# A change to a kernel

A Trainium2 kernel in raw Bass. Each change is traced through the code before it is run; then its result is given, and at the end why.

## The inputs

The reference program's inputs, by name, type and shape:

~~~text
L0_attn_x: float32 [16, 512, 128]
L0_attn_Wq: float32 [16, 64, 128]
L0_attn_bq: float32 [16, 64]
L0_attn_Wk: float32 [16, 64, 128]
L0_attn_bk: float32 [16, 64]
L0_attn_Wv: float32 [16, 64, 128]
L0_attn_bv: float32 [16, 64]
L0_attn_proj: float32 [1024, 128]
L0_ffn_W: float32 [128, 128]
L0_ffn_Wp: float32 [32, 128]
L0_ffn_bp: float32 [32]
L0_ffn_sim: float32 [32, 4]
L0_ffn_temp: float32 [1]
L0_ffn_Wd0: float32 [1, 128]
L0_ffn_Wu0: float32 [128, 1]
L0_ffn_Wd1: float32 [2, 128]
L0_ffn_Wu1: float32 [128, 2]
L0_ffn_Wd2: float32 [4, 128]
L0_ffn_Wu2: float32 [128, 4]
L0_ffn_Wd3: float32 [8, 128]
L0_ffn_Wu3: float32 [128, 8]
~~~

## The kernel

This version passes the check below. Parts that the changes do not touch are left out, as marked.

~~~python
from contextlib import ExitStack
import concourse.bass as bass
from concourse import mybir
F32 = mybir.dt.float32
F32R = mybir.dt.float32r
ALU = mybir.AluOpType
ACT = mybir.ActivationFunctionType
AX_X = mybir.AxisListType.X
P = 128
NBATCH, S, E = 16, 512, 128
H, DH = 16, 64
NPAIR = H // 2
NBLK = S // P
RANKS = (1, 2, 4, 8)
NEXP = len(RANKS)
RSUM = sum(RANKS)
PROJ = 32
NRD = PROJ + RSUM
RPAD = 48
PARTS, PART = 3, 32
LN_EPS = 1e-5
CLAMP_MAX = 4.605170185988092
L2_EPS = 1e-12
INV_SCALE = 1.0 / DH ** 0.5
MASKED = -1e30
HUGE = 3e38
UNITS = NPAIR * NBLK
OCT = 8
NOCT = H // OCT
OCT_PAIRS = OCT // 2
OCT_STEPS = OCT_PAIRS * NBLK
ROWS = S // H
LAG_T = 3
LAG_PV = (8, 10)
LAG_Z = (9, 11)
LAG_OUT = ((27, 31, 35, 39), (25, 27, 31, 35))
NROT = 4
JOBS = {}
LEAD = {"k": NBLK, "q": NBLK + 1}
# ... lines 40 to 42 left out
JOBS[6] = ("router", 0)
JOBS[25] = ("xt", 0)
JOBS[26] = ("gated", 0)
V_STEPS = (29, 30, 1, 5, 9, 13, 17, 21)
for _n, _s in enumerate(V_STEPS):
    JOBS[_s] = ("v", _n)
AHEAD = (25, 27, 28, 29, 30, 31)
KEY_STEPS = sorted(_s for _s in JOBS if JOBS[_s][0] == "k")
HI_KINDS = ("q", "k", "xt")
STEP_ROUTER, STEP_GATED = 6, 26
STEP_EVAC, STEP_BASE, STEP_OUT, STEP_FINAL, STEP_LORA = 20, 23, 22, 23, 29
STEPS_STATS, STEP_AGGR, STEP_VAR = (15, 19), 20, 21
STEP_PRODUCTS, STEP_UNORM, STEP_EXPERTS = 8, 12, 17
R_CHAIN = 20
R_FIRST = 23
def bank_of(s):
    return s % 2
def count_jobs(s, kinds=None):
    jobs = [j for j in JOBS if bank_of(j) == bank_of(s) and (kinds is None or JOBS[j][0] in kinds)]
    return len([j for j in jobs if j in AHEAD]) + len([j for j in jobs if j <= s]), len(jobs)
class Counts:
    def __init__(self, eng, b):
        self.eng, self.b, self.base = eng, b, {}
    def at(self, per_batch, k):
        if isinstance(self.b, int):
            return self.b * per_batch + k
        if per_batch not in self.base:
            self.base[per_batch] = self.eng.snap(self.b * per_batch)
        return self.base[per_batch] + k if k else self.base[per_batch]
    def fixed(self, value):
        if not isinstance(value, int):
            self.eng.compute_val(value)
        return value
    def head(self, s, h):
        return self.at(2 * UNITS, 2 * s + h + 1)
    def unit(self, s):
        return self.at(UNITS, s + 1)
    def values(self, p, h):
        return self.at(H, 2 * p + h + 1)
    def oct(self, o):
        return self.at(NOCT, o + 1)
    def job(self, s, back=0):
        n, per_batch = count_jobs(s)
        return self.at(per_batch, n - back * per_batch)
    def hi(self, s, back=0):
        n, per_batch = count_jobs(s, HI_KINDS)
        return self.at(per_batch, n - back * per_batch)
def due(s, lag, every, first, tail):
    n, rest = divmod(s - lag, every)
    return None if rest or (first and n < 0) or (tail and n >= 0) else n
def wait(eng, semaphore, value):
    if not isinstance(value, int) or value > 0:
        eng.wait_ge(semaphore, value)
def own(h):
    return slice(DH * h, DH * h + DH)
def other(h):
    return own(1 - h)
def width(s):
    return P * (s % NBLK + 1)
def build(nc, x, Wq, bq, Wk, bk, Wv, bv, proj, W, Wp, bp, sim, temp, Wd, Wu, out):
    with ExitStack() as ctx:
        def sb(name, shape, dt=F32):
            return ctx.enter_context(nc.sbuf_tensor(name, shape, dt))
        def psum(name):
            return ctx.enter_context(nc.psum_tensor(name, [P, S], F32))
        def sem(name):
            return ctx.enter_context(nc.semaphore(name))
        scores = [psum(f"scores{h}") for h in range(2)]
        ptp = [psum(f"ptp{h}") for h in range(2)]
        zp = psum("zp")
        outp = psum("outp")
        jobp = [psum(f"jobp{n}") for n in range(2)]
        weight_banks = [*scores, *ptp, zp, outp]
        w_hi = [sb(f"w_hi{n}", [P, H * DH], F32R) for n in range(3)]
        w_lo = [sb(f"w_lo{n}", [P, H * DH], F32R) for n in range(3)]
        projs = sb("projs", [P, NPAIR, E])
        proj_hi = sb("proj_hi", [P, NPAIR, E], F32R)
        proj_lo = sb("proj_lo", [P, NPAIR, E], F32R)
        small_in = sb("small_in", [P, 3, P])
        bqk_in = sb("bqk_in", [2 * NPAIR, P])
        wt_hi = sb("wt_hi", [P, E], F32R)
        wt_lo = sb("wt_lo", [P, E], F32R)
        wrd = sb("wrd", [P, NRD])
        up_parts = sb("up_parts", [P, PARTS, PART], F32R)
        wut = sb("wut", [PARTS * PART, E], F32R)
        bqk = sb("bqk", [P, 2 * NPAIR])
        bv_b = sb("bv_b", [P, H * DH])
        bv8 = sb("bv8", [P, H * DH])
        bp_b = sb("bp_b", [P, PROJ])
        sim_b = sb("sim_b", [P, PROJ, NEXP])
        sim_sq = sb("sim_sq", [P, PROJ, NEXP])
        sim_unit = sb("sim_unit", [P, NEXP, PROJ])
        simn = sb("simn", [P, NEXP, PROJ])
        sim_norm = sb("sim_norm", [P, 4, NEXP])
        temp_b = sb("temp_b", [P, 1])
        temp_c = sb("temp_c", [P, 1])
        gate_scale = sb("gate_scale", [P, 1])
        ident = sb("ident", [P, P])
        mask = sb("mask", [P, S])
# ... lines 142 to 145 left out
        eps = sb("eps", [P, NBLK])
        var_eps = sb("var_eps", [P, NBLK])
        rstd = sb("rstd", [P, NBLK])
        xc = sb("xc", [P, NBLK, E])
        xn = sb("xn", [P, NBLK, E])
        xt = sb("xt", [P, S])
        xt_hi = sb("xt_hi", [P, S], F32R)
        xt_lo = sb("xt_lo", [P, S], F32R)
        xres = sb("xres", [P, NBLK, E])
        osb = sb("osb", [P, NBLK, E])
        q_parts = sb("q_parts", [P, 2, 2, S], F32R)
        k_twice = sb("k_twice", [P, 2, 2, S], F32R)
        k_hi = sb("k_hi", [P, 2, S], F32R)
        k_lo = sb("k_lo", [P, 2, S], F32R)
        v_sb = sb("v_sb", [P, NBLK, H * DH])
        sm = sb("sm", [P, 2, 2, S])
        nmax = sb("nmax", [P, NROT, 2])
        den = sb("den", [P, NROT, 2])
        rden = sb("rden", [P, NROT, 2])
        prob = sb("prob", [P, NROT, 2, S])
        pt = sb("pt", [P, 2, 2, NBLK, S])
        w_in = [pt[:, n // 2, n % 2, 0:2, :].rearrange("p a (c e) -> p (a c) e", e=E) for n in range(3)]
        z_hi = sb("z_hi", [P, 2, NPAIR, OCT, ROWS], F32R)
        z_lo = sb("z_lo", [P, 2, NPAIR, OCT, ROWS], F32R)
        y_t = sb("y_t", [P, S])
        u = sb("u", [P, NBLK, PROJ])
        dn = sb("dn", [P, NBLK, RSUM])
        usq = sb("usq", [P, NBLK, PROJ])
        unorm = sb("unorm", [P, 4, NBLK])
        uprod = sb("uprod", [P, NBLK, NEXP, PROJ])
        lg = sb("lg", [P, 7, NBLK, NEXP])
        row = sb("row", [P, 5, NBLK])
        gated = sb("gated", [P, NBLK, RSUM])
        gated_parts = sb("gated_parts", [P, NBLK, PARTS, PART], F32R)
        gated_t = sb("gated_t", [PARTS * PART, S], F32R)
        w_loaded = [sem(f"w_loaded{n}") for n in range(3)]
        bqk_loaded = sem("bqk_loaded")
        proj_loaded = sem("proj_loaded")
        proj_split = sem("proj_split")
        bv_loaded = sem("bv_loaded")
        sim_loaded = sem("sim_loaded")
        small_loaded = sem("small_loaded")
        xin_loaded = sem("xin_loaded")
        xres_loaded = sem("xres_loaded")
        out_stored = sem("out_stored")
        zeroed = sem("zeroed")
        k_copied = sem("k_copied")
        consts_ready = sem("consts_ready")
        wbank_ready = sem("wbank_ready")
        w_hi_ready = sem("w_hi_ready")
        w_lo_ready = sem("w_lo_ready")
        up_ready = sem("up_ready")
        bqk_bank_ready = sem("bqk_bank_ready")
        bqk_ready = sem("bqk_ready")
        small_bank_ready = sem("small_bank_ready")
        small_ready = sem("small_ready")
        setup_chain = sem("setup_chain")
        simsq_ready = sem("simsq_ready")
        simnorm_ready = sem("simnorm_ready")
# ... lines 205 to 226 left out
        job_hi = [sem(f"job_hi{n}") for n in range(2)]
        job_done = [sem(f"job_done{n}") for n in range(2)]
# ... lines 229 to 236 left out
        def z_views(p, h):
            half = zp[:, S // 2 * h:S // 2 * (h + 1)].rearrange("p (r c) -> p c r", c=NPAIR)
            o, head = p // OCT_PAIRS % 2, 2 * (p % OCT_PAIRS) + h
            return z_hi[:, o, :, head, :], half, z_lo[:, o, :, head, :]
        block = ctx.enter_context(nc.Block())
        n_small = 3 + 2 * NEXP
        @block.sync
        def _(sp):
            def tok(t):
                return t.rearrange("(n p) e -> p n e", p=P)
            sp.dma_start(xin[:], tok(x[0])).then_inc(xin_loaded, 16)
            def load_weights(n, w):
                sp.dma_start(w_in[n], w.rearrange("(c a) d e -> (a d) c e", a=2)).then_inc(w_loaded[n], 16)
            load_weights(0, Wq)
            for n, t in enumerate((bq, bk)):
                sp.dma_start(bqk_in[NPAIR * n:NPAIR * (n + 1), :],
                             t.rearrange("(c a) d -> c (a d)", a=2)).then_inc(bqk_loaded, 16)
            load_weights(1, Wk)
            sp.dma_start(sim_b[:].rearrange("p a b -> p (a b)"),
                         sim.rearrange("a b -> (a b)").partition_broadcast(P)).then_inc(sim_loaded, 16)
            sp.dma_start(temp_b[:], temp.partition_broadcast(P)).then_inc(sim_loaded, 16)
            load_weights(2, Wv)
            sp.dma_start(bv_b[:], bv.rearrange("h d -> (h d)").partition_broadcast(P)).then_inc(bv_loaded, 16)
            sp.dma_start(small_in[:, 0, :], W).then_inc(small_loaded, 16)
            sp.dma_start(small_in[0:PROJ, 1, :], Wp).then_inc(small_loaded, 16)
            r0 = 0
            for n, r in enumerate(RANKS):
                sp.dma_start(small_in[PROJ + r0:PROJ + r0 + r, 1, :], Wd[n]).then_inc(small_loaded, 16)
                sp.dma_start(small_in[:, 2, r0:r0 + r], Wu[n]).then_inc(small_loaded, 16)
                r0 += r
            sp.dma_start(bp_b[:], bp.partition_broadcast(P)).then_inc(small_loaded, 16)
            sp.dma_start(projs[:], proj.rearrange("(c p) e -> p c e", p=P)).then_inc(proj_loaded, 16)
            def rows(t, b):
                if isinstance(b, int):
                    return tok(t[b])
                return t[bass.ds(b, 1), :, :].rearrange("o (n p) e -> p (o n) e", p=P)
            def copy_keys(c, s):
                n = JOBS[s][1]
                sp.wait_ge(job_hi[bank_of(s)], c.hi(s))
                for h in range(2):
                    for half in (own(h), other(h)):
                        sp.dma_start(k_twice[half, h, n % 2, :].bitcast(F32),
                                     k_hi[own(h), n % 2, :].bitcast(F32)).then_inc(k_copied, 16)
            def batch(b):
                c = Counts(sp, b)
                first, last = b == 0 if isinstance(b, int) else False, b is last_batch
                if not last:
                    sp.wait_ge(xn_ready, c.at(1, 1))
                    sp.dma_start(xin[:], rows(x, b + 1)).then_inc(xin_loaded, 16)
                for s in KEY_STEPS:
                    if s < STEP_FINAL:
                        copy_keys(c, s)
                if not first:
                    sp.wait_ge(final_ready, c.at(1, 0))
                    sp.dma_start(rows(out, b - 1), osb[:]).then_inc(out_stored, 16)
                    sp.wait_ge(out_stored, c.at(16, 0))
                sp.dma_start(xres[:], rows(x, b)).then_inc(xres_loaded, 16)
                for s in KEY_STEPS:
                    if s >= STEP_FINAL and not (last and s in AHEAD):
                        copy_keys(c, s)
            last_batch = NBATCH - 1
            copy_keys(Counts(sp, -1), KEY_STEPS[-1])
            batch(0)
            with sp.Fori(1, last_batch) as b:
                batch(b)
            batch(last_batch)
            sp.wait_ge(final_ready, NBATCH)
            sp.dma_start(tok(out[last_batch]), osb[:]).then_inc(out_stored, 16)
            sp.wait_ge(out_stored, 16 * NBATCH)
        @block.gpsimd
        def _(pool):
            nc.gpsimd.memset(ident[:], 0.0).then_inc(zeroed, 1)
            nc.gpsimd.memset(mask[:], 0.0).then_inc(zeroed, 1)
            nc.gpsimd.memset(power[:, 0, :], -0.5).then_inc(zeroed, 1)
            nc.gpsimd.memset(power[:, 1, :], 0.5).then_inc(zeroed, 1)
            nc.gpsimd.memset(gated_parts[:].bitcast(F32), 0.0).then_inc(zeroed, 1)
            nc.gpsimd.memset(up_parts[:].bitcast(F32), 0.0).then_inc(zeroed, 1)
            pool.wait_ge(zeroed, 6)
            nc.gpsimd.affine_select(out=ident[:], in_=ident[:], compare_op=ALU.not_equal, fill=1.0,
                                    base=0, pattern=[[-1, P]], channel_multiplier=1).then_inc(consts_ready, 1)
            for odd in range(2):
                pool.wait_ge(consts_ready, 1 + odd)
                diagonal = mask[64 * odd:64 * odd + 64, S - P:S]
                nc.gpsimd.affine_select(out=diagonal, in_=diagonal, compare_op=ALU.is_ge, fill=MASKED,
                                        base=odd, pattern=[[-1, P]], channel_multiplier=2).then_inc(consts_ready, 1)
            def layernorm(c):
                pool.wait_ge(var_ready, c.at(1, 2))
                nc.gpsimd.tensor_tensor(rstd[:], var_eps[:], power[:, 0, :], ALU.pow).then_inc(rstd_ready, 1)
                nc.gpsimd.tensor_tensor(xc[:], xin[:], meanvar[:, :, 0:1].to_broadcast([P, NBLK, E]), ALU.subtract)\
                    .then_inc(ln_centred, 1)
                pool.wait_ge(ln_centred, c.at(1, 2))
                pool.wait_ge(rstd_ready, c.at(1, 2))
                nc.gpsimd.tensor_tensor(xn[:], xc[:], rstd[:].unsqueeze(2).to_broadcast([P, NBLK, E]), ALU.mult)\
                    .then_inc(xn_ready, 1)
            pool.wait_ge(consts_ready, 3)
            layernorm(Counts(pool, -1))
            pool.wait_ge(proj_loaded, 16)
            nc.gpsimd.tensor_copy(proj_hi[:], projs[:]).then_inc(proj_split, 1)
            pool.wait_ge(proj_split, 1)
            nc.gpsimd.tensor_tensor(proj_lo[:], projs[:], proj_hi[:].bitcast(F32), ALU.subtract).then_inc(proj_split, 1)
            pool.wait_ge(simsq_ready, 1)
            nc.gpsimd.tensor_tensor(sim_norm[:, 1, :], sim_norm[:, 0, :], power[:, 1, 0:NEXP], ALU.pow)\
                .then_inc(simnorm_ready, 1)
            def normalise(c, s):
                pool.wait_ge(r_ready, c.unit(s))
                for h in range(2):
                    part = prob[:, s % NROT, h, 0:width(s)]
                    scale = rden[:, s % NROT, h:h + 1].to_broadcast([P, width(s)])
                    nc.gpsimd.tensor_tensor(part, part, scale, ALU.mult).then_inc(pn_ready, 1)
            def batch(b, last):
                c = Counts(pool, b)
                for s in range(UNITS):
                    if s == STEP_UNORM:
                        pool.wait_ge(unorm_ready, c.at(1, 1))
                        nc.gpsimd.tensor_tensor(unorm[:, 1, :], unorm[:, 0, :], power[:, 1, :], ALU.pow)\
                            .then_inc(unorm_root, 1)
                    if s == STEP_PRODUCTS:
                        pool.wait_ge(simn_ready, 1)
                        pool.wait_ge(job_done[bank_of(STEP_ROUTER)], c.job(STEP_ROUTER))
                        nc.gpsimd.tensor_tensor(usq[:], u[:], u[:], ALU.mult)
                        nc.gpsimd.tensor_tensor(uprod[:], u[:].unsqueeze(2).to_broadcast([P, NBLK, NEXP, PROJ]),
                                                simn[:].unsqueeze(1).to_broadcast([P, NBLK, NEXP, PROJ]), ALU.mult)\
                            .then_inc(products_ready, 1)
                    normalise(c, s)
                    if s == STEP_VAR and not last:
                        layernorm(c)
# ... lines 363 to 367 left out
        def _(act):
            def weights(n):
                for bank in (2 * n, 2 * n + 1):
                    act.wait_ge(wbank_ready, bank + 1)
                    nc.scalar.activation(w_hi[n][:, S * (bank % 2):S * (bank % 2) + S], weight_banks[bank][:], ACT.Copy)\
                        .then_inc(w_hi_ready, 1)
            def job(c, s, back=0):
                kind, n = JOBS[s]
                bank = bank_of(s)
                if kind not in HI_KINDS:
                    return
                act.wait_ge(job_ready[bank], c.job(s, back))
                if kind == "xt":
                    nc.scalar.activation(xt_hi[:], jobp[bank][:], ACT.Copy)
                    nc.scalar.activation(xt[:], jobp[bank][:], ACT.Copy).then_inc(job_hi[bank], 1)
                elif kind == "k":
                    nc.scalar.activation(k_hi[:, n % 2, :], jobp[bank][:], ACT.Identity,
                                         bias=bqk[:, NPAIR + n:NPAIR + n + 1]).then_inc(job_hi[bank], 1)
                else:
                    for h in range(2):
                        done = nc.scalar.activation(q_parts[own(h), h, n % 2, :], jobp[bank][own(h), :],
                                                    ACT.Identity, bias=bqk[own(h), n:n + 1])
                    done.then_inc(job_hi[bank], 1)
            def evacuate_z(c, p, h):
                act.wait_ge(pv_ready, c.values(p, h))
                if p % OCT_PAIRS == 0 and h == 0:
                    wait(act, o_ready, c.oct(p // OCT_PAIRS - 2))
                nc.scalar.activation(*z_views(p, h)[0:2], ACT.Copy).then_inc(z_hi_ready, 1)
            def evacuate_sum(c):
                act.wait_ge(o_ready, c.at(NOCT, 0))
                nc.scalar.activation(y_t[:], outp[:], ACT.Copy).then_inc(y_copied, 1)
            def exponentials(c, s):
                for h in range(2):
                    act.wait_ge(sm_ready, c.head(s, h))
                    wait(act, t_ready, c.head(s - NROT, h))
                    nc.scalar.activation(prob[:, s % NROT, h, 0:width(s)], sm[:, s % 2, h, 0:width(s)], ACT.Exp,
                                         bias=nmax[:, s % NROT, h:h + 1], scale=-1.0,
                                         accum_out=den[:, s % NROT, h:h + 1]).then_inc(p_ready, 1)
            def evacuate_pt(c, s):
                act.wait_ge(t_ready, c.head(s, 0))
                i, p = s % NBLK, s // NBLK
                if i == 0:
                    wait(act, pv_ready, c.values(p - 2, 0))
                src = ptp[0][:, 0:width(s)].rearrange("p (j q) -> p j q", q=P)
                nc.scalar.activation(pt[:, p % 2, 0, 0:i + 1, P * i:P * i + P], src, ACT.Copy)\
                    .then_inc(pt_ready[0], 1)
            weights(0)
            weights(1)
            act.wait_ge(bqk_ready, 1)
            for s in AHEAD:
                job(Counts(act, -1), s)
                if JOBS[s][0] == "xt":
                    weights(2)
                if JOBS[s][0] == "k":
# ... lines 422 to 443 left out
            def batch(b, first, last):
                c = Counts(act, b)
                for s in range(UNITS):
                    step(c, s, first, last)
# ... lines 448 to 450 left out
            batch(NBATCH - 1, False, True)
            c = Counts(act, NBATCH)
            for s in range(STEP_EVAC + 1):
                step(c, s, tail=True)
        @block.vector
        def _(dve):
            def statistics(c, half):
                dve.wait_ge(xin_loaded, c.at(16, 32))
                for n in range(2 * half, 2 * half + 2):
                    last = nc.vector.bn_stats(stats[:, n, :], xin[:, n, :])
                if half == 1:
                    last.then_inc(ln_chain, 1)
            def aggregates(c):
                dve.wait_ge(ln_chain, c.at(2, 3))
                nc.vector.memset(eps[:], LN_EPS)
                for n in range(NBLK):
                    last = nc.vector.bn_aggr(meanvar[:, n, :], stats[:, n, :])
                last.then_inc(ln_chain, 1)
            def variances(c):
                dve.wait_ge(ln_chain, c.at(2, 4))
                nc.vector.tensor_tensor(var_eps[:], meanvar[:, :, 1], eps[:], ALU.add).then_inc(var_ready, 1)
            def job(c, s, back=0):
                kind, n = JOBS[s]
                bank = bank_of(s)
                src = jobp[bank]
                if kind in HI_KINDS:
                    dve.wait_ge(job_hi[bank], c.hi(s, back))
                else:
                    dve.wait_ge(job_ready[bank], c.job(s, back))
                if kind == "k":
                    done = nc.vector.scalar_tensor_tensor(
                        out=k_lo[:, n % 2, :], in0=src[:], scalar=bqk[:, NPAIR + n:NPAIR + n + 1],
                        in1=k_hi[:, n % 2, :].bitcast(F32), op0=ALU.add, op1=ALU.subtract)
                elif kind == "q":
                    for h in range(2):
                        done = nc.vector.scalar_tensor_tensor(
                            out=q_parts[other(h), h, n % 2, :], in0=src[own(h), :], scalar=bqk[own(h), n:n + 1],
                            in1=q_parts[own(h), h, n % 2, :].bitcast(F32), op0=ALU.add, op1=ALU.subtract)
                elif kind == "xt":
                    done = nc.vector.tensor_tensor(xt_lo[:], src[:], xt_hi[:].bitcast(F32), ALU.subtract)
                elif kind == "v":
                    cols = slice(S * (n // NBLK), S * (n // NBLK) + S)
                    done = nc.vector.scalar_tensor_tensor(
                        out=v_sb[:, n % NBLK, cols], in0=src[:], scalar=INV_SCALE, in1=bv8[:, cols],
                        op0=ALU.mult, op1=ALU.add)
                elif kind == "router":
                    rd = src[:, 0:NBLK * RPAD].rearrange("p (n r) -> p n r", r=RPAD)
                    nc.vector.tensor_tensor(u[:], rd[:, :, 0:PROJ],
                                            bp_b[:].unsqueeze(1).to_broadcast([P, NBLK, PROJ]), ALU.add)
                    done = nc.vector.tensor_copy(dn[:], rd[:, :, PROJ:NRD])
                else:
                    done = nc.vector.tensor_copy(gated_t[:], src[0:PARTS * PART, :])
                done.then_inc(job_done[bank], 1)
            before = Counts(dve, -1)
            for half in range(2):
                statistics(before, half)
            aggregates(before)
            variances(before)
            links = [0]
            def link(ins):
                links[0] += 1
                ins.then_inc(setup_chain, 1)
                dve.wait_ge(setup_chain, links[0])
            def weights(n):
                for bank in (2 * n, 2 * n + 1):
                    dve.wait_ge(w_hi_ready, bank + 1)
                    cols = slice(S * (bank % 2), S * (bank % 2) + S)
                    nc.vector.tensor_tensor(w_lo[n][:, cols], weight_banks[bank][:], w_hi[n][:, cols].bitcast(F32),
                                            ALU.subtract).then_inc(w_lo_ready, 1)
            weights(0)
            dve.wait_ge(bqk_bank_ready, 1)
            nc.vector.tensor_copy(bqk[:], jobp[0][:, 0:2 * NPAIR]).then_inc(bqk_ready, 1)
            weights(1)
            for s in AHEAD:
                job(before, s)
                if JOBS[s][0] == "xt":
                    weights(2)
                    dve.wait_ge(sim_loaded, 32)
                    nc.vector.tensor_scalar(temp_c[:], temp_b[:], CLAMP_MAX, None, ALU.min).then_inc(temp_ready, 1)
                if JOBS[s][0] == "k":
                    dve.wait_ge(bv_loaded, 16)
                    link(nc.vector.tensor_scalar(bv8[:], bv_b[:], INV_SCALE, None, ALU.mult))
            dve.wait_ge(small_loaded, 16 * n_small)
            up = small_in[:, 2, 0:RSUM]
            nc.vector.tensor_copy(up_parts[:, 0, 0:RSUM], up)
            link(nc.vector.tensor_copy(up_parts[:, 1, 0:RSUM], up))
            nc.vector.tensor_tensor(up_parts[:, 2, 0:RSUM], up, up_parts[:, 0, 0:RSUM].bitcast(F32), ALU.subtract)\
                .then_inc(up_ready, 1)
            link(nc.vector.tensor_tensor(sim_sq[:], sim_b[:], sim_b[:], ALU.mult))
            nc.vector.tensor_reduce(sim_norm[:, 0, :], sim_sq[:].rearrange("p a b -> p b a"), AX_X, ALU.add)\
                .then_inc(simsq_ready, 1)
            def rest():
                dve.wait_ge(small_bank_ready, 1)
                link(nc.vector.tensor_copy(wt_hi[:], zp[:, 0:P]))
                nc.vector.tensor_tensor(wt_lo[:], zp[:, 0:P], wt_hi[:].bitcast(F32), ALU.subtract).then_inc(small_ready, 1)
                nc.vector.tensor_copy(wrd[:], zp[:, P:P + NRD]).then_inc(small_ready, 1)
                nc.vector.tensor_copy(wut[:], zp[0:PARTS * PART, 2 * P:3 * P]).then_inc(small_ready, 1)
                dve.wait_ge(simnorm_ready, 1)
                link(nc.vector.tensor_scalar(sim_norm[:, 2, :], sim_norm[:, 1, :], L2_EPS, None, ALU.max))
                link(nc.vector.reciprocal(sim_norm[:, 3, :], sim_norm[:, 2, :]))
                link(nc.vector.tensor_tensor(sim_unit[:], sim_b[:].rearrange("p a b -> p b a"),
                                             sim_norm[:, 3, :].unsqueeze(2).to_broadcast([P, NEXP, PROJ]), ALU.mult))
                dve.wait_ge(gate_scale_ready, 1)
                nc.vector.tensor_scalar(simn[:], sim_unit[:], gate_scale[:, 0:1], None, ALU.mult).then_inc(simn_ready, 1)
            def reciprocals(c, s):
                dve.wait_ge(p_ready, c.head(s, 1))
                nc.vector.reciprocal(rden[:, s % NROT, :], den[:, s % NROT, :]).then_inc(r_ready, 1)
            def maximum(c, s):
                cols = width(s)
                for h in range(2):
                    scored, read = c.fixed(c.head(s, h)), c.fixed(c.head(s - 2, h))
                    dve.wait_ge(consts_ready, 3)
                    dve.wait_ge(s_ready, scored)
                    wait(dve, p_ready, read)
                    nc.vector.tensor_tensor_reduce(
                        out=sm[:, s % 2, h, 0:cols], in0=scores[h][:, 0:cols], in1=mask[:, S - cols:S],
                        scale=-INV_SCALE, scalar=HUGE, op0=ALU.add, op1=ALU.min,
                        accum_out=nmax[:, s % NROT, h:h + 1]).then_inc(sm_ready, 1)
            def evacuate_pt(c, s):
                dve.wait_ge(t_ready, c.head(s, 1))
                i, p = s % NBLK, s // NBLK
                if i == 0:
                    wait(dve, pv_ready, c.values(p - 2, 1))
                src = ptp[1][:, 0:width(s)].rearrange("p (j q) -> p j q", q=P)
                nc.vector.tensor_copy(pt[:, p % 2, 1, 0:i + 1, P * i:P * i + P], src).then_inc(pt_ready[1], 1)
            def low_z(c, p, h):
                dve.wait_ge(z_hi_ready, c.values(p, h))
                high, half, low = z_views(p, h)
                nc.vector.tensor_tensor(low, half, high.bitcast(F32), ALU.subtract).then_inc(z_ready, 1)
            def final(c):
                dve.wait_ge(y_ready, c.at(1, 0))
                dve.wait_ge(xres_loaded, c.at(16, 0))
                nc.vector.tensor_tensor(osb[:].rearrange("p n e -> p (n e)"), jobp[bank_of(STEP_OUT)][:],
                                        xres[:].rearrange("p n e -> p (n e)"), ALU.add).then_inc(final_ready, 1)
            def router(c, t):
                def prior(n):
                    dve.wait_ge(r_chain, c.at(R_CHAIN, n))
                def over_experts(m):
                    return m.unsqueeze(2).to_broadcast([P, NBLK, NEXP])
# ... lines 590 to 592 left out
                if t == 0:
                    dve.wait_ge(products_ready, c.at(1, 1))
                    nc.vector.tensor_reduce(unorm[:, 0, :], usq[:], AX_X, ALU.add).then_inc(unorm_ready, 1)
                    nc.vector.tensor_reduce(lg[:, 0, :, :], uprod[:], AX_X, ALU.add).then_inc(r_chain, 1)
                if t == 4:
                    dve.wait_ge(unorm_root, c.at(1, 1))
                    nc.vector.tensor_scalar(unorm[:, 2, :], unorm[:, 1, :], L2_EPS, None, ALU.max).then_inc(r_chain, 1)
                if t == 5:
                    prior(2)
# ... lines 602 to 613 left out
                if t == 13:
                    dve.wait_ge(lg_exp, c.at(1, 1))
                    nc.vector.tensor_reduce(row[:, 1, :], exps, AX_X, ALU.add).then_inc(r_chain, 1)
                if t == 14:
                    prior(6)
                    nc.vector.reciprocal(row[:, 2, :], row[:, 1, :]).then_inc(r_chain, 1)
                if t == 15:
                    prior(7)
                    nc.vector.tensor_tensor(weights, exps, over_experts(row[:, 2, :]), ALU.mult).then_inc(r_chain, 1)
                if t == 16:
                    prior(8)
# ... lines 625 to 639 left out
                if t == 25:
                    prior(17)
                    nc.vector.tensor_tensor(routed, weights, chosen, ALU.mult).then_inc(r_chain, 1)
                if t == 26:
                    prior(18)
# ... lines 645 to 688 left out
            def batch(b, first, last):
                c = Counts(dve, b)
                for s in range(UNITS):
                    step(c, s, first, last)
                    if first and s == 1:
                        rest()
# ... lines 695 to 702 left out
        def _(pe):
            def job(c, s):
                kind, n = JOBS[s]
                bank = bank_of(s)
                dst = jobp[bank]
                if s == STEP_OUT + 2:
                    wait(pe, final_ready, c.at(1, 0))
                wait(pe, job_done[bank], c.job(s) - 1)
                if kind in ("q", "k"):
                    w = 0 if kind == "q" else 1
                    cols = slice(P * n, P * n + P)
                    for a, m in ((w_hi, xt_hi), (w_hi, xt_lo), (w_lo, xt_hi)):
                        tokens = m[:].rearrange("p (i q t) -> p i t q", q=P // 2, t=2) if kind == "q" else m[:]
                        done = nc.tensor.matmul(dst[:], a[w][:, cols], tokens, start=a is w_hi and m is xt_hi,
                                                stop=a is w_lo)
                elif kind == "v":
                    cols, keys = slice(S * (n // NBLK), S * (n // NBLK) + S), slice(P * (n % NBLK), P * (n % NBLK) + P)
                    for a, m in ((xt_hi, w_hi), (xt_hi, w_lo), (xt_lo, w_hi)):
                        done = nc.tensor.matmul(dst[:], a[:, keys], m[2][:, cols], start=a is xt_hi and m is w_hi,
                                                stop=a is xt_lo)
                elif kind == "xt":
                    pe.wait_ge(xn_ready, c.at(1, 2))
                    for i in range(NBLK):
                        done = nc.tensor.transpose(dst[:, P * i:P * i + P], xn[:, i, :], ident[:])
                elif kind == "router":
                    pe.wait_ge(small_ready, 3)
                    for i in range(NBLK):
                        done = nc.tensor.matmul(dst[:, RPAD * i:RPAD * i + NRD], xt[:, P * i:P * i + P], wrd[:],
                                                start=True, stop=True)
                else:
                    pe.wait_ge(gated_ready, c.at(1, 1))
                    for i in range(NBLK):
                        done = nc.tensor.transpose(dst[0:PARTS * PART, P * i:P * i + P],
                                                   gated_parts[:, i, :, :].rearrange("p a b -> p (a b)").bitcast(F32),
                                                   ident[:])
                done.then_inc(job_ready[bank], 1)
            def weights(n):
                pe.wait_ge(w_loaded[n], 16)
                for bank in (2 * n, 2 * n + 1):
                    for j in range(4):
                        last = nc.tensor.transpose(weight_banks[bank][:, P * j:P * j + P],
                                                   w_in[n][:, 4 * (bank % 2) + j, :], ident[:])
                    last.then_inc(wbank_ready, 1)
            pe.wait_ge(consts_ready, 1)
            weights(0)
            pe.wait_ge(bqk_loaded, 32)
            nc.tensor.transpose(jobp[0][:, 0:2 * NPAIR], bqk_in[:], ident[0:2 * NPAIR, 0:2 * NPAIR])\
                .then_inc(bqk_bank_ready, 1)
            weights(1)
            for s in AHEAD:
                kind = JOBS[s][0]
                if kind == "q":
                    pe.wait_ge(w_lo_ready, 2)
                if kind == "k":
                    pe.wait_ge(w_lo_ready, 4)
                    pe.wait_ge(bqk_ready, 1)
                if kind == "v":
                    pe.wait_ge(w_lo_ready, 6)
                job(Counts(pe, -1), s)
                if kind == "xt":
                    weights(2)
            def rest():
                pe.wait_ge(small_loaded, 16 * n_small)
                nc.tensor.transpose(zp[:, 0:P], small_in[:, 0, :], ident[:])
                nc.tensor.transpose(zp[:, P:P + NRD], small_in[0:NRD, 1, :], ident[0:NRD, 0:NRD])
                pe.wait_ge(up_ready, 1)
                nc.tensor.transpose(zp[0:PARTS * PART, 2 * P:3 * P],
                                    up_parts[:].rearrange("p a b -> p (a b)").bitcast(F32), ident[:])\
                    .then_inc(small_bank_ready, 1)
            def score(c, s):
                i, p = s % NBLK, s // NBLK
                if i == 0:
                    for ahead in LEAD.values():
                        js = (s - ahead) % UNITS
                        pe.wait_ge(job_done[bank_of(js)], c.job(js, back=int(s < ahead)))
                    pe.wait_ge(k_copied, c.at(64 * NPAIR, 64 * (p + 1)))
                queries = slice(P * i, P * i + P)
                for h in range(2):
                    wait(pe, sm_ready, c.head(s - 1, h))
                    nc.tensor.matmul(scores[h][:, 0:width(s)], q_parts[:, h, p % 2, queries],
                                     k_twice[:, h, p % 2, 0:width(s)], start=True, stop=False)
                for h in range(2):
                    nc.tensor.matmul(scores[h][:, 0:width(s)], q_parts[own(h), h, p % 2, queries],
                                     k_lo[own(h), p % 2, 0:width(s)], start=False, stop=True).then_inc(s_ready, 1)
            def transpose(c, s):
                for h in range(2):
                    pe.wait_ge(pn_ready, c.head(s, h))
                    wait(pe, pt_ready[h], c.unit(s - 1))
                    for j in range(s % NBLK + 1):
                        done = nc.tensor.transpose(ptp[h][:, P * j:P * j + P], prob[:, s % NROT, h, P * j:P * j + P],
                                                   ident[:])
                    done.then_inc(t_ready, 1)
            def values(c, p, h):
                pe.wait_ge(pt_ready[h], c.unit(NBLK * p + NBLK - 1))
                wait(pe, z_ready, c.values(p, h) - 1)
                if h == 0 and p in (0, NPAIR // 2):
                    for bank in range(2):
                        made = [js for js in V_STEPS[:4] if js not in AHEAD] if p == 0 else V_STEPS[4:]
                        made = [js for js in made if bank_of(js) == bank]
                        if made:
                            pe.wait_ge(job_done[bank], c.job(max(made)))
                col = DH * (2 * (p % NPAIR) + h)
                z0 = S // 2 * h
                for j in reversed(range(NBLK)):
                    for odd in range(2):
                        seen = pt[:, p % 2, h, j, :].rearrange("p (i t q) -> p i t q", t=2, q=P // 2)[:, j:, odd, :]
                        done = nc.tensor.matmul(zp[DH * odd:DH * odd + DH, z0 + P // 2 * j:z0 + S // 2],
                                                v_sb[:, j, col:col + DH], seen, start=j == NBLK - 1, stop=j == 0,
                                                skip_group_check=True)
                done.then_inc(pv_ready, 1)
            def project(c, o, quarter):
                pe.wait_ge(z_ready, c.values(OCT_PAIRS * (o + 1) - 1, 1))
                pe.wait_ge(proj_split, 2)
                cols = OCT * ROWS * (o % NOCT)
                for n in range(NPAIR // 4 * quarter, NPAIR // 4 * (quarter + 1)):
                    for a, m in ((proj_hi, z_hi), (proj_hi, z_lo), (proj_lo, z_hi)):
                        done = nc.tensor.matmul(outp[:, cols:cols + OCT * ROWS], a[:, n, :], m[:, o % 2, n, :, :],
                                                start=False, stop=False, skip_group_check=True)
                if quarter == 3:
                    done.then_inc(o_ready, 1)
            def base(c):
                wait(pe, y_copied, c.at(1, 0))
                for a, m in ((wt_hi, xt_hi), (wt_hi, xt_lo), (wt_lo, xt_hi)):
                    nc.tensor.matmul(outp[:], a[:], m[:], start=a is wt_hi and m is xt_hi, stop=False,
                                     skip_group_check=True)
            def lora(c):
                pe.wait_ge(job_done[bank_of(STEP_GATED)], c.job(STEP_GATED))
                nc.tensor.matmul(outp[:], wut[:], gated_t[:], start=False, stop=False, skip_group_check=True)
            def transpose_sum(c, tail):
                bank = bank_of(STEP_OUT)
                if not tail:
                    pe.wait_ge(job_done[bank], c.job(STEP_OUT))
                pe.wait_ge(y_copied, c.at(1, 0))
                for i in range(NBLK):
                    cols = slice(P * i, P * i + P)
                    done = nc.tensor.transpose(jobp[bank][:, cols], y_t[:, cols], ident[:])
                done.then_inc(y_ready, 1)
            def step(c, s, first=False, last=False, tail=False):
                if not tail:
# ... lines 842 to 864 left out
            def batch(b, first, last):
                c = Counts(pe, b)
                for s in range(UNITS):
                    step(c, s, first, last)
                    if first and s == 0:
                        rest()
# ... lines 871 to 877 left out
_INS = ["x", "Wq", "bq", "Wk", "bk", "Wv", "bv", "proj"]
_FFN = ["W", "Wp", "bp", "sim", "temp"]
_NAMES = ([f"L0_attn_{n}" for n in _INS] + [f"L0_ffn_{n}" for n in _FFN]
          + [f"L0_ffn_Wd{n}" for n in range(NEXP)] + [f"L0_ffn_Wu{n}" for n in range(NEXP)])
def kernel(**inputs):
# ... lines 883 to 888 left out
    for name in _NAMES:
        a = _np.ascontiguousarray(inputs[name])
        arrays[f"in_{name}_dram"] = a
        args.append(nc.dram_tensor(f"in_{name}_dram", a.shape, _mybir.dt.from_np(a.dtype), kind="ExternalInput").ap())
    out = nc.dram_tensor("out_0_dram", (NBATCH, S, E), F32, kind="ExternalOutput").ap()
# ... lines 894 to 897 left out
~~~

## The check

Each version is built for the chip and then run in the instruction-level simulator with its race detector on. The run must end, and the outputs must be finite and agree with the reference within bounds. A version can fail by a data race, a semaphore race, a deadlock, NaN or inf, wrong values, a read of memory that it has not written, or a refusal by the build. The simulator fills memory that was never written with NaN and refuses most reads of bytes that still belong to an earlier tile.

## Change 1, to the kernel above

~~~diff
--- before.py
+++ after.py
@@ -115,7 +115,6 @@
         weight_banks = [*scores, *ptp, zp, outp]
         w_hi = [sb(f"w_hi{n}", [P, H * DH], F32R) for n in range(3)]
         w_lo = [sb(f"w_lo{n}", [P, H * DH], F32R) for n in range(3)]
-        projs = sb("projs", [P, NPAIR, E])
         proj_hi = sb("proj_hi", [P, NPAIR, E], F32R)
         proj_lo = sb("proj_lo", [P, NPAIR, E], F32R)
         small_in = sb("small_in", [P, 3, P])
@@ -126,7 +125,6 @@
         up_parts = sb("up_parts", [P, PARTS, PART], F32R)
         wut = sb("wut", [PARTS * PART, E], F32R)
         bqk = sb("bqk", [P, 2 * NPAIR])
-        bv_b = sb("bv_b", [P, H * DH])
         bv8 = sb("bv8", [P, H * DH])
         bp_b = sb("bp_b", [P, PROJ])
         sim_b = sb("sim_b", [P, PROJ, NEXP])
@@ -155,6 +153,8 @@
         osb = sb("osb", [P, NBLK, E])
         q_parts = sb("q_parts", [P, 2, 2, S], F32R)
         k_twice = sb("k_twice", [P, 2, 2, S], F32R)
+        q_hi = sb("q_hi", [P, 2, S], F32R)
+        q_lo = sb("q_lo", [P, 2, S], F32R)
         k_hi = sb("k_hi", [P, 2, S], F32R)
         k_lo = sb("k_lo", [P, 2, S], F32R)
         v_sb = sb("v_sb", [P, NBLK, H * DH])
@@ -164,7 +164,7 @@
         rden = sb("rden", [P, NROT, 2])
         prob = sb("prob", [P, NROT, 2, S])
         pt = sb("pt", [P, 2, 2, NBLK, S])
-        w_in = [pt[:, n // 2, n % 2, 0:2, :].rearrange("p a (c e) -> p (a c) e", e=E) for n in range(3)]
+        *w_in, projs = [pt[:, n // 2, n % 2, 0:2, :].rearrange("p a (c e) -> p (a c) e", e=E) for n in range(4)]
         z_hi = sb("z_hi", [P, 2, NPAIR, OCT, ROWS], F32R)
         z_lo = sb("z_lo", [P, 2, NPAIR, OCT, ROWS], F32R)
         y_t = sb("y_t", [P, S])
@@ -189,7 +189,7 @@
         xres_loaded = sem("xres_loaded")
         out_stored = sem("out_stored")
         zeroed = sem("zeroed")
-        k_copied = sem("k_copied")
+        qk_copied = [sem(f"qk_copied{n}") for n in range(2)]
         consts_ready = sem("consts_ready")
         wbank_ready = sem("wbank_ready")
         w_hi_ready = sem("w_hi_ready")
@@ -256,7 +256,7 @@
                          sim.rearrange("a b -> (a b)").partition_broadcast(P)).then_inc(sim_loaded, 16)
             sp.dma_start(temp_b[:], temp.partition_broadcast(P)).then_inc(sim_loaded, 16)
             load_weights(2, Wv)
-            sp.dma_start(bv_b[:], bv.rearrange("h d -> (h d)").partition_broadcast(P)).then_inc(bv_loaded, 16)
+            sp.dma_start(bv8[:], bv.rearrange("h d -> (h d)").partition_broadcast(P)).then_inc(bv_loaded, 16)
             sp.dma_start(small_in[:, 0, :], W).then_inc(small_loaded, 16)
             sp.dma_start(small_in[0:PROJ, 1, :], Wp).then_inc(small_loaded, 16)
             r0 = 0
@@ -265,18 +265,23 @@
                 sp.dma_start(small_in[:, 2, r0:r0 + r], Wu[n]).then_inc(small_loaded, 16)
                 r0 += r
             sp.dma_start(bp_b[:], bp.partition_broadcast(P)).then_inc(small_loaded, 16)
-            sp.dma_start(projs[:], proj.rearrange("(c p) e -> p c e", p=P)).then_inc(proj_loaded, 16)
+            sp.dma_start(projs, proj.rearrange("(c p) e -> p c e", p=P)).then_inc(proj_loaded, 16)
             def rows(t, b):
                 if isinstance(b, int):
                     return tok(t[b])
                 return t[bass.ds(b, 1), :, :].rearrange("o (n p) e -> p (o n) e", p=P)
-            def copy_keys(c, s):
-                n = JOBS[s][1]
+            def copy(n, dst, src):
+                sp.dma_start(dst.bitcast(F32), src.bitcast(F32)).then_inc(qk_copied[n % 2], 16)
+            def stack(c, s):
+                n, back = JOBS[s][1], int(s == 0)
+                sp.wait_ge(job_done[bank_of(s - 1)], c.job((s - 1) % UNITS, back))
+                for h in range(2):
+                    copy(n, q_parts[own(h), h, n % 2, :], q_hi[own(h), n % 2, :])
+                    copy(n, q_parts[other(h), h, n % 2, :], q_lo[own(h), n % 2, :])
                 sp.wait_ge(job_hi[bank_of(s)], c.hi(s))
                 for h in range(2):
                     for half in (own(h), other(h)):
-                        sp.dma_start(k_twice[half, h, n % 2, :].bitcast(F32),
-                                     k_hi[own(h), n % 2, :].bitcast(F32)).then_inc(k_copied, 16)
+                        copy(n, k_twice[half, h, n % 2, :], k_hi[own(h), n % 2, :])
             def batch(b):
                 c = Counts(sp, b)
                 first, last = b == 0 if isinstance(b, int) else False, b is last_batch
@@ -285,7 +290,7 @@
                     sp.dma_start(xin[:], rows(x, b + 1)).then_inc(xin_loaded, 16)
                 for s in KEY_STEPS:
                     if s < STEP_FINAL:
-                        copy_keys(c, s)
+                        stack(c, s)
                 if not first:
                     sp.wait_ge(final_ready, c.at(1, 0))
                     sp.dma_start(rows(out, b - 1), osb[:]).then_inc(out_stored, 16)
@@ -293,9 +298,9 @@
                 sp.dma_start(xres[:], rows(x, b)).then_inc(xres_loaded, 16)
                 for s in KEY_STEPS:
                     if s >= STEP_FINAL and not (last and s in AHEAD):
-                        copy_keys(c, s)
+                        stack(c, s)
             last_batch = NBATCH - 1
-            copy_keys(Counts(sp, -1), KEY_STEPS[-1])
+            stack(Counts(sp, -1), KEY_STEPS[-1])
             batch(0)
             with sp.Fori(1, last_batch) as b:
                 batch(b)
@@ -331,9 +336,9 @@
             pool.wait_ge(consts_ready, 3)
             layernorm(Counts(pool, -1))
             pool.wait_ge(proj_loaded, 16)
-            nc.gpsimd.tensor_copy(proj_hi[:], projs[:]).then_inc(proj_split, 1)
+            nc.gpsimd.tensor_copy(proj_hi[:], projs).then_inc(proj_split, 1)
             pool.wait_ge(proj_split, 1)
-            nc.gpsimd.tensor_tensor(proj_lo[:], projs[:], proj_hi[:].bitcast(F32), ALU.subtract).then_inc(proj_split, 1)
+            nc.gpsimd.tensor_tensor(proj_lo[:], projs, proj_hi[:].bitcast(F32), ALU.subtract).then_inc(proj_split, 1)
             pool.wait_ge(simsq_ready, 1)
             nc.gpsimd.tensor_tensor(sim_norm[:, 1, :], sim_norm[:, 0, :], power[:, 1, 0:NEXP], ALU.pow)\
                 .then_inc(simnorm_ready, 1)
@@ -380,14 +385,10 @@
                 if kind == "xt":
                     nc.scalar.activation(xt_hi[:], jobp[bank][:], ACT.Copy)
                     nc.scalar.activation(xt[:], jobp[bank][:], ACT.Copy).then_inc(job_hi[bank], 1)
-                elif kind == "k":
-                    nc.scalar.activation(k_hi[:, n % 2, :], jobp[bank][:], ACT.Identity,
-                                         bias=bqk[:, NPAIR + n:NPAIR + n + 1]).then_inc(job_hi[bank], 1)
                 else:
-                    for h in range(2):
-                        done = nc.scalar.activation(q_parts[own(h), h, n % 2, :], jobp[bank][own(h), :],
-                                                    ACT.Identity, bias=bqk[own(h), n:n + 1])
-                    done.then_inc(job_hi[bank], 1)
+                    dst, col = (q_hi, n) if kind == "q" else (k_hi, NPAIR + n)
+                    nc.scalar.activation(dst[:, n % 2, :], jobp[bank][:], ACT.Identity, bias=bqk[:, col:col + 1])\
+                        .then_inc(job_hi[bank], 1)
             def evacuate_z(c, p, h):
                 act.wait_ge(pv_ready, c.values(p, h))
                 if p % OCT_PAIRS == 0 and h == 0:
@@ -477,15 +478,11 @@
                     dve.wait_ge(job_hi[bank], c.hi(s, back))
                 else:
                     dve.wait_ge(job_ready[bank], c.job(s, back))
-                if kind == "k":
+                if kind in ("q", "k"):
+                    hi, lo, col = (q_hi, q_lo, n) if kind == "q" else (k_hi, k_lo, NPAIR + n)
                     done = nc.vector.scalar_tensor_tensor(
-                        out=k_lo[:, n % 2, :], in0=src[:], scalar=bqk[:, NPAIR + n:NPAIR + n + 1],
-                        in1=k_hi[:, n % 2, :].bitcast(F32), op0=ALU.add, op1=ALU.subtract)
-                elif kind == "q":
-                    for h in range(2):
-                        done = nc.vector.scalar_tensor_tensor(
-                            out=q_parts[other(h), h, n % 2, :], in0=src[own(h), :], scalar=bqk[own(h), n:n + 1],
-                            in1=q_parts[own(h), h, n % 2, :].bitcast(F32), op0=ALU.add, op1=ALU.subtract)
+                        out=lo[:, n % 2, :], in0=src[:], scalar=bqk[:, col:col + 1],
+                        in1=hi[:, n % 2, :].bitcast(F32), op0=ALU.add, op1=ALU.subtract)
                 elif kind == "xt":
                     done = nc.vector.tensor_tensor(xt_lo[:], src[:], xt_hi[:].bitcast(F32), ALU.subtract)
                 elif kind == "v":
@@ -529,7 +526,7 @@
                     nc.vector.tensor_scalar(temp_c[:], temp_b[:], CLAMP_MAX, None, ALU.min).then_inc(temp_ready, 1)
                 if JOBS[s][0] == "k":
                     dve.wait_ge(bv_loaded, 16)
-                    link(nc.vector.tensor_scalar(bv8[:], bv_b[:], INV_SCALE, None, ALU.mult))
+                    link(nc.vector.tensor_scalar(bv8[:], bv8[:], INV_SCALE, None, ALU.mult))
             dve.wait_ge(small_loaded, 16 * n_small)
             up = small_in[:, 2, 0:RSUM]
             nc.vector.tensor_copy(up_parts[:, 0, 0:RSUM], up)
@@ -775,7 +772,7 @@
                     for ahead in LEAD.values():
                         js = (s - ahead) % UNITS
                         pe.wait_ge(job_done[bank_of(js)], c.job(js, back=int(s < ahead)))
-                    pe.wait_ge(k_copied, c.at(64 * NPAIR, 64 * (p + 1)))
+                    pe.wait_ge(qk_copied[p % 2], c.at(64 * NPAIR, 128 * (p // 2 + 1)))
                 queries = slice(P * i, P * i + P)
                 for h in range(2):
                     wait(pe, sm_ready, c.head(s - 1, h))
~~~

### Trace

1. The diff in order:
- `projs` and `bv_b` lose their SBUF tensors. `q_hi` and `q_lo`, each `[P, 2, S]` F32R, are added.
- `projs` becomes a fourth view in `pt`. `k_copied` becomes the list `qk_copied`, two semaphores.
- The `bv` DMA lands in `bv8`, and the `proj` DMA lands in the `pt` view.
- `copy_keys` becomes `stack`: a wait on `job_done`, four q copies, the `job_hi` wait, four k copies. The callers are renamed.
- Gpsimd reads `projs` as an access pattern.
- ACT writes `q_hi` over 128 partitions, and DVE writes `q_lo`. Neither writes `q_parts` any more.
- `bv8` is scaled in place.
- The PE score wait becomes `qk_copied[p % 2]` with `128 * (p // 2 + 1)`.

2. Space. Removed per partition: `projs` 8*128*4 = 4096 B and `bv_b` 1024*4 = 4096 B. Added: `q_hi` and `q_lo`, 2*512*4 = 4096 B each. The net change is 0, and one semaphore is added.

3. Does the `projs` view have the right shape and place? For n=3, `pt[:, 1, 1, 0:2, :]` is `[P, 2, 512]`, and the rearrange gives `[P, 8, 128]`, equal to `proj_hi` and to the `p c e` source. The starred assignment leaves three entries in `w_in`, at (0,0), (0,1) and (1,0). Block (1,1) overlaps none of them.

4. Can block (1,1) be overwritten before gpsimd has read it? Its first other writer is DVE `evacuate_pt` for odd p, h=1, so s=4. It begins with `dve.wait_ge(t_ready, c.head(s, 1))`. That increment follows PE `transpose(4)`, which waits on `pn_ready` from `normalise(c, 4)`. Gpsimd issues that after `pool.wait_ge(proj_loaded, 16)`, the `proj_hi` copy and the `proj_lo` subtraction. The Trainium skill warns that consecutive Pool instructions are no barrier between cores, but each core starts the next instruction only after finishing its own share, and completion needs all eight cores. A completed `normalise(4)` therefore means every core has finished reading `projs`. The DMA write precedes that through `proj_loaded`.

5. Is `bv8` scaled safely? DVE waits `bv_loaded` 16, reads and writes identical addresses element for element, and `link` then waits for completion. This occurs once, after the job at 28, before the v job at 29 reads `bv8`. The skill's hazard concerns partial overlap, with port 1 starting half-way; here each port writes only what it has read itself.

6. Counts for the jobs. The mapping lines are left out, but `LEAD` and the score wait fix them: k(n) is at (4n-4)%32 and q(n) at (4n-5)%32. `KEY_STEPS` is 0, 4, ..., 28 with n = 1, 2, ..., 7, 0. Bank 1 holds 8 q, 7 v and one xt: 16 jobs, 4 ahead (25, 27, 29, 31). Bank 0 holds 8 k, router, gated and one v: 11, 2 ahead.

7. Does `stack` wait for the right q?
- Before the loop, s=28, n=0: `job(27)` at b=-1 is -16+4+14 = 2, which is xt then q0. `hi(28)` is -8+1+8 = 1. Both are right.
- Batch 0, s=0, n=1: `bank_of(-1)` is 1, and `(s - 1) % UNITS` is 31 with back=1, giving 4+16-16 = 4, the fourth ahead job, q1.
- Batch 0, s=4, n=2: `job(3)` is 4+2 = 6 (jobs 1 and 3).
- Middle batch: 16b plus the same numbers. SP already snaps bases for 16 and for 8, so no new multiplier appears.
- Last batch: s=28 is skipped by `last and s in AHEAD`; s=0 waits 16*15+4, met by batch 14's step 31; s=24 waits for q7 at step 23.

8. Are the copied bytes written? `job_done` for q comes from DVE writing `q_lo`, after DVE waited on `job_hi`, which ACT raised on `q_hi`. One wait thus covers both. `k_hi` is covered by the `job_hi` wait.

9. Is the content the same? For h=0: `q_parts[0:64]` gets hi and `q_parts[64:128]` gets lo, both from partitions 0:64. For h=1, hi goes to 64:128 and lo to 0:64, both from 64:128. This matches the removed `own(h)` and `other(h)` writes. The ACT bias is column n for q and 8+n for k. The F32 bitcast on both DMA sides avoids a cast, which would need the gpsimd queue. ACT reads PSUM into SBUF; DVE has one PSUM input and one SBUF input. These operands are legal.

10. Can the score wait pass early? Each pair now issues 8 DMAs of 16, so 128. Four pairs per parity per batch give 512 = 64*NPAIR. For p=0 the value is 128, p=1 128, p=2 256, p=7 512; in batch b, 512b is added. Could pair p+2 on the same semaphore supply counts meant for p? Its first copies wait for q(p+2), a PE job at step 4p+3, after the score at 4p has passed its wait. Pair p+1 can be early, since its q is made at 4p-1, but it counts on the other semaphore. The skill's shared-count danger is thereby excluded.

11. Are q buffers reused too soon? ACT overwrites `q_hi[n % 2]` for q(n+2) after `job_ready` of the PE job at 4n+3. PE passed the full 128 for pair n at step 4n, so the DMA reads have landed. `q_lo` follows through `job_hi`. Across batches, pair 6 is waited at 24 and q0 is made at 27; pair 7 is waited at 28 and q1 made at 31.

12. Is `q_parts[n % 2]` overwritten while pair n-2 is still being scored? The order inside PE's `step` is left out. The removed ACT and DVE writes sat exactly where the `q_hi` and `q_lo` writes now sit, and the copies wait for `job_done` after both. Whatever ordered those writes after the score at 4n-5 also orders the DMA. The `k_twice` copies keep their `job_hi` wait.

13. Can SP block in a circle? Setup loads are all issued without waits. `stack(20)`, serving score 24, precedes the `final_ready` wait; `stack(24)` follows it, as the key copy did, and needs q7 from step 23, while score 28 is its consumer. The added wait concerns a job one step earlier than the k job already awaited. At s=0, q1 was made in the previous batch. No cycle appears.

14. Weighing. No printed line gives a fault. The riskiest new access is the DMA into `q_parts` from the reused `q_hi` and `q_lo`; `sp.wait_ge(job_done[bank_of(s - 1)], ...)` and `pe.wait_ge(qk_copied[p % 2], ...)` close it on both sides. What remains is the left-out `step` order and any unseen use of a removed name. The forecast is a pass.

Verdict before the run: it passes the check (chance of passing: 92 in 100).

### Result

The version passed the check.

## Why change 1 passed

A near version was refused by the build:

~~~text
AssertionError: ran out of SBUF while allocating tensor gated_parts (dt.float32r[128, 4, 3, 32]); need 1536B, have 528B (base=228816, top=229344)
  line 892, in kernel: build(nc, *args[:13], args[13:17], args[17:21], out)
  line 180, in build: gated_parts = sb("gated_parts", [P, NBLK, PARTS, PART], F32R)
  line 105, in sb: return ctx.enter_context(nc.sbuf_tensor(name, shape, dt))
~~~

From that version to this one (the hunks that bear on the fault; 3 others are left out):

~~~diff
--- before.py
+++ after.py
@@ -126,5 +126,4 @@
         wut = sb("wut", [PARTS * PART, E], F32R)
         bqk = sb("bqk", [P, 2 * NPAIR])
-        bv_b = sb("bv_b", [P, H * DH])
         bv8 = sb("bv8", [P, H * DH])
         bp_b = sb("bp_b", [P, PROJ])
@@ -258,5 +257,5 @@
             sp.dma_start(temp_b[:], temp.partition_broadcast(P)).then_inc(sim_loaded, 16)
             load_weights(2, Wv)
-            sp.dma_start(bv_b[:], bv.rearrange("h d -> (h d)").partition_broadcast(P)).then_inc(bv_loaded, 16)
+            sp.dma_start(bv8[:], bv.rearrange("h d -> (h d)").partition_broadcast(P)).then_inc(bv_loaded, 16)
             sp.dma_start(small_in[:, 0, :], W).then_inc(small_loaded, 16)
             sp.dma_start(small_in[0:PROJ, 1, :], Wp).then_inc(small_loaded, 16)
@@ -528,5 +527,5 @@
                 if JOBS[s][0] == "k":
                     dve.wait_ge(bv_loaded, 16)
-                    link(nc.vector.tensor_scalar(bv8[:], bv_b[:], INV_SCALE, None, ALU.mult))
+                    link(nc.vector.tensor_scalar(bv8[:], bv8[:], INV_SCALE, None, ALU.mult))
             dve.wait_ge(small_loaded, 16 * n_small)
             up = small_in[:, 2, 0:RSUM]
~~~

Space is where this change could most easily have broken. `q_hi` and `q_lo` each take 2 × 512 × 4 = 4096 B per partition, 8192 B together. Moving `projs` into `pt` and dropping `bv_b` return 4096 B each, so the SBUF total equals that of the passing kernel.

The near version had no separate `projs` but kept `bv_b`, 4096 B above that total. Its build stopped at `gated_parts`: "need 1536B, have 528B". `gated_t`, allocated next, takes 512 × 4 = 2048 B more, so the printed tensors needed 3584 B and were more than 3,000 B short. Without `bv_b` there are 528 + 4096 = 4624 B, leaving about 1,000 B after both. The rule is the builder's and comes from the message: a tensor must fit below the printed `top`.

Reusing `bv8` is sound because `dve.wait_ge(bv_loaded, 16)` orders the DMA before the in-place scaling, which reads and writes the same elements, and `link` waits for its completion before the v job.

The `projs` view is kept by the chain from `proj_split` through `normalise` and `t_ready` to the first overwrite of its block at s=4. Three further hunks between the two versions are left out, and the refused build says nothing about what they change.

The trace in hindsight. The forecast was right. Step 2 decided it: 8192 B removed and 8192 B added, and the near version's message shows how little slack there was. Steps 4 and 5 close the two reuses of memory that pay for the new buffers, and step 10 closes the early-count risk. Step 12 rests on the left-out body of PE `step`, and step 6 takes the k and q mapping from `LEAD` because the lines that put those jobs into `JOBS` are left out. The pass settles both doubts for the simulator only; on the chip the version was not run.

To carry over. When a change adds SBUF buffers to a nearly full kernel, balance them in bytes per partition against those removed, and for each buffer folded into another, find the wait that orders the load, the last read and the next overwrite.
